# Layer-0 linear attention: the key sum over token tiles is formed on GpSimd before the ones-matmul, and the GpSimd trip order is rearranged to suit

A Trainium2 kernel in raw Bass, reviewed for correctness before it was run.

## The reference

~~~python
import numpy as np
import jax
import jax.numpy as jnp
def _softmax(x, axis=-1):
    return jax.nn.softmax(x, axis=axis)
def _gelu(x):
    return jax.nn.gelu(x, approximate=True)
def _silu(x):
    return jax.nn.silu(x)
def _sigmoid(x):
    return jax.nn.sigmoid(x)
def _layernorm(x, axis=-1, eps=1e-05):
    m = jnp.mean(x, axis=axis, keepdims=True)
    v = jnp.var(x, axis=axis, keepdims=True)
    return (x - m) / jnp.sqrt(v + eps)
def _scatter_add(tgt, idx, src, axis=0):
    return tgt.at[idx].add(src)
def _segment_sum(src, seg, n):
    return jax.ops.segment_sum(src, seg, n)
kernel_name = 'mk_seq_postln_d2_jaxref_r8_9c2f17'
def setup_inputs(seed: int=0):
    np.random.seed(seed)
    _w = jnp.asarray
    def _L0_attn_setup():
        import jax, jax.numpy as jnp
        import numpy as np
        H = 16
        KVH = 4
        D = 128
        HID = 256
        EPS = 1e-06
        GROUPS = H // KVH
        def elu_plus_one(x):
            return jax.nn.elu(x) + 1.0
        def _repeat_kv(x, b, s):
            x = x.reshape(b, s, KVH, 1, D)
            x = jnp.broadcast_to(x, (b, s, KVH, GROUPS, D))
            return x.reshape(b, s, H * D)
        def _split_heads(x, b, s, nh):
            return x.reshape(b, s, nh, D).transpose(0, 2, 1, 3)
        key = jax.random.key(seed)
        ks = jax.random.split(key, 8)
        s = 0.02
        return {'hidden_states': jax.random.normal(ks[0], (2, 512, HID), jnp.float32), 'Wq': jax.random.normal(ks[1], (H * D, HID), jnp.float32) * s, 'bq': jnp.zeros((H * D,), jnp.float32), 'Wk': jax.random.normal(ks[2], (KVH * D, HID), jnp.float32) * s, 'bk': jnp.zeros((KVH * D,), jnp.float32), 'Wv': jax.random.normal(ks[3], (KVH * D, HID), jnp.float32) * s, 'bv': jnp.zeros((KVH * D,), jnp.float32), 'Wo': jax.random.normal(ks[4], (HID, H * D), jnp.float32) * s}
    _L0_attn_in = _L0_attn_setup()
    def _L0_ffn_setup():
        import jax, jax.numpy as jnp
        import numpy as np
        B, T, D = (4, 128, 256)
        N, S, H = (8, 8, 8)
        ETA = 1.0
        key = jax.random.key(seed)
        ks = jax.random.split(key, 9)
        return {'x': jax.random.normal(ks[0], (B, T, D), jnp.float32), 'select_weight': jax.random.normal(ks[1], (N, D, S), jnp.float32) / D, 'select_mean_diff': jax.random.normal(ks[2], (N, D), jnp.float32) / D, 'imp_center': jax.random.normal(ks[3], (N,), jnp.float32), 'imp_slope': jax.random.normal(ks[4], (N,), jnp.float32) * 5.0, 'lora_update': jax.random.normal(ks[5], (N, D, H), jnp.float32) * 0.02, 'lora_degen': jax.random.normal(ks[6], (N, D, H), jnp.float32) * 0.02, 'bias_w': jax.random.normal(ks[7], (N, D), jnp.float32) * 0.02, 'debias_w': jax.random.normal(ks[8], (N, D), jnp.float32) * 0.02}
    _L0_ffn_in = _L0_ffn_setup()
    def _L1_attn_setup():
        import jax, jax.numpy as jnp
        import numpy as np
        D_MODEL = 256
        NUM_HEADS = 16
        HEAD_DIM = D_MODEL // NUM_HEADS
        key = jax.random.key(seed)
        ks = jax.random.split(key, 6)
        B, T = (4, 256)
        x = jax.random.normal(ks[0], (B, T, D_MODEL), dtype=jnp.float32)
        s = 1.0 / np.sqrt(D_MODEL)
        Wq = jax.random.normal(ks[1], (D_MODEL, D_MODEL), dtype=jnp.float32) * s
        Wk = jax.random.normal(ks[2], (D_MODEL, D_MODEL), dtype=jnp.float32) * s
        Wv = jax.random.normal(ks[3], (D_MODEL, D_MODEL), dtype=jnp.float32) * s
        Wo = jax.random.normal(ks[4], (D_MODEL, D_MODEL), dtype=jnp.float32) * s
        bo = jax.random.normal(ks[5], (D_MODEL,), dtype=jnp.float32) * 0.01
        return {'x': x, 'Wq': Wq, 'Wk': Wk, 'Wv': Wv, 'Wo': Wo, 'bo': bo}
    _L1_attn_in = _L1_attn_setup()
    def _L1_ffn_setup():
        import jax, jax.numpy as jnp
        import numpy as np
        B, S, H = (4, 256, 256)
        E = 8
        F = H // E
        TOPK = 2
        LORA_R = 16
        LORA_SCALE = 1.0
        key = jax.random.key(seed)
        ks = jax.random.split(key, 7)
        x = jax.random.normal(ks[0], (B, S, H), dtype=jnp.float32)
        G = jax.random.normal(ks[1], (H, E), dtype=jnp.float32)
        gate_w = jax.random.normal(ks[2], (E, F, H), dtype=jnp.float32) * np.float32(np.sqrt(2.0 / H))
        up_w = jax.random.normal(ks[3], (E, F, H), dtype=jnp.float32) * np.float32(np.sqrt(2.0 / H))
        down_w = jax.random.normal(ks[4], (E, H, F), dtype=jnp.float32) * np.float32(np.sqrt(2.0 / F))
        lora_A = jax.random.normal(ks[5], (E, LORA_R, H), dtype=jnp.float32) * np.float32(np.sqrt(2.0 / H))
        lora_B = jax.random.normal(ks[6], (E, H, LORA_R), dtype=jnp.float32) * np.float32(np.sqrt(2.0 / LORA_R))
        return {'x': x, 'G': G, 'gate_w': gate_w, 'up_w': up_w, 'down_w': down_w, 'lora_A': lora_A, 'lora_B': lora_B}
    _L1_ffn_in = _L1_ffn_setup()
    _d = {'L0_attn_hidden_states': _L0_attn_in['hidden_states'], 'L0_attn_Wq': _L0_attn_in['Wq'], 'L0_attn_bq': _L0_attn_in['bq'], 'L0_attn_Wk': _L0_attn_in['Wk'], 'L0_attn_bk': _L0_attn_in['bk'], 'L0_attn_Wv': _L0_attn_in['Wv'], 'L0_attn_bv': _L0_attn_in['bv'], 'L0_attn_Wo': _L0_attn_in['Wo'], 'L0_ffn_select_weight': _L0_ffn_in['select_weight'], 'L0_ffn_select_mean_diff': _L0_ffn_in['select_mean_diff'], 'L0_ffn_imp_center': _L0_ffn_in['imp_center'], 'L0_ffn_imp_slope': _L0_ffn_in['imp_slope'], 'L0_ffn_lora_update': _L0_ffn_in['lora_update'], 'L0_ffn_lora_degen': _L0_ffn_in['lora_degen'], 'L0_ffn_bias_w': _L0_ffn_in['bias_w'], 'L0_ffn_debias_w': _L0_ffn_in['debias_w'], 'L1_attn_Wq': _L1_attn_in['Wq'], 'L1_attn_Wk': _L1_attn_in['Wk'], 'L1_attn_Wv': _L1_attn_in['Wv'], 'L1_attn_Wo': _L1_attn_in['Wo'], 'L1_attn_bo': _L1_attn_in['bo'], 'L1_ffn_G': _L1_ffn_in['G'], 'L1_ffn_gate_w': _L1_ffn_in['gate_w'], 'L1_ffn_up_w': _L1_ffn_in['up_w'], 'L1_ffn_down_w': _L1_ffn_in['down_w'], 'L1_ffn_lora_A': _L1_ffn_in['lora_A'], 'L1_ffn_lora_B': _L1_ffn_in['lora_B']}
    _x0 = _d['L0_attn_hidden_states']
    _d['L0_attn_hidden_states'] = jax.random.normal(jax.random.fold_in(jax.random.key(seed), 1), (4, 512, 256), dtype=_x0.dtype)
    del _x0
    return _d
def reference(L0_attn_hidden_states, L0_attn_Wq, L0_attn_bq, L0_attn_Wk, L0_attn_bk, L0_attn_Wv, L0_attn_bv, L0_attn_Wo, L0_ffn_select_weight, L0_ffn_select_mean_diff, L0_ffn_imp_center, L0_ffn_imp_slope, L0_ffn_lora_update, L0_ffn_lora_degen, L0_ffn_bias_w, L0_ffn_debias_w, L1_attn_Wq, L1_attn_Wk, L1_attn_Wv, L1_attn_Wo, L1_attn_bo, L1_ffn_G, L1_ffn_gate_w, L1_ffn_up_w, L1_ffn_down_w, L1_ffn_lora_A, L1_ffn_lora_B):
    def _L0_attn_ref(hidden_states, Wq, bq, Wk, bk, Wv, bv, Wo):
        import jax, jax.numpy as jnp
        import numpy as np
        H = 16
        KVH = 4
        D = 128
        HID = 256
        EPS = 1e-06
        GROUPS = H // KVH
        def elu_plus_one(x):
            return jax.nn.elu(x) + 1.0
        def _repeat_kv(x, b, s):
            x = x.reshape(b, s, KVH, 1, D)
            x = jnp.broadcast_to(x, (b, s, KVH, GROUPS, D))
            return x.reshape(b, s, H * D)
        def _split_heads(x, b, s, nh):
            return x.reshape(b, s, nh, D).transpose(0, 2, 1, 3)
        b, s, _ = hidden_states.shape
        q = hidden_states @ Wq.T + bq
        k = hidden_states @ Wk.T + bk
        v = hidden_states @ Wv.T + bv
        k = _repeat_kv(k, b, s)
        v = _repeat_kv(v, b, s)
        q = _split_heads(q, b, s, H)
        k = _split_heads(k, b, s, H)
        v = _split_heads(v, b, s, H)
        sq = elu_plus_one(q)
        sk = elu_plus_one(k)
        kv = jnp.einsum('bhsd,bhse->bhde', sk, v)
        qkv = jnp.einsum('bhsd,bhde->bhse', sq, kv)
        k_sum = sk.sum(axis=2)
        norm = jnp.einsum('bhsd,bhd->bhs', sq, k_sum)
        attn = qkv / (norm[..., None] + EPS)
        attn = attn.transpose(0, 2, 1, 3).reshape(b, s, H * D)
        return attn @ Wo.T
    def _L0_ffn_ref(x, select_weight, select_mean_diff, imp_center, imp_slope, lora_update, lora_degen, bias_w, debias_w):
        import jax, jax.numpy as jnp
        import numpy as np
        B, T, D = (4, 128, 256)
        N, S, H = (8, 8, 8)
        ETA = 1.0
        x_diff = x[:, None, :, :] - select_mean_diff[None, :, None, :]
        x_diff = x_diff / jnp.linalg.norm(x_diff, axis=3, keepdims=True)
        cont = jnp.einsum('nds,bntd->bnts', select_weight, x_diff) ** 2
        score = cont.sum(axis=-1)
        gate = jax.nn.sigmoid(imp_slope[None, :, None] * (score - imp_center[None, :, None]))
        sel_scale = gate.max(axis=1)[..., None]
        sel_idx = gate.argmax(axis=1)
        debias = jnp.take(debias_w, sel_idx, axis=0)
        bias = jnp.take(bias_w, sel_idx, axis=0)
        upd = jnp.take(lora_update, sel_idx, axis=0)
        dgn = jnp.take(lora_degen, sel_idx, axis=0)
        x_debias = x - debias
        mod_x = jnp.einsum('btdh,btd->bth', upd, x_debias)
        degen_up = jnp.einsum('btdh,bth->btd', dgn, mod_x)
        mod_x_bias = ETA * (bias + degen_up)
        return (1.0 - sel_scale) * x + sel_scale * mod_x_bias
    def _L1_attn_ref(x, Wq, Wk, Wv, Wo, bo):
        import jax, jax.numpy as jnp
        import numpy as np
        D_MODEL = 256
        NUM_HEADS = 16
        HEAD_DIM = D_MODEL // NUM_HEADS
        B, T, D = x.shape
        H, hd = (NUM_HEADS, HEAD_DIM)
        q = (x @ Wq).reshape(B, T, H, hd).transpose(0, 2, 1, 3)
        k = (x @ Wk).reshape(B, T, H, hd).transpose(0, 2, 1, 3)
        v = (x @ Wv).reshape(B, T, H, hd).transpose(0, 2, 1, 3)
        logits = jnp.einsum('bhqd,bhkd->bhqk', q, k) / jnp.sqrt(jnp.float32(hd))
        weights = jax.nn.softmax(logits, axis=-1)
        ctx = jnp.einsum('bhqk,bhkd->bhqd', weights, v)
        ctx = jnp.transpose(ctx, (0, 1, 3, 2)).reshape(B, T, D)
        return ctx @ Wo + bo
    def _L1_ffn_ref(x, G, gate_w, up_w, down_w, lora_A, lora_B):
        import jax, jax.numpy as jnp
        import numpy as np
        B, S, H = (4, 256, 256)
        E = 8
        F = H // E
        TOPK = 2
        LORA_R = 16
        LORA_SCALE = 1.0
        scores = jax.nn.softmax(jnp.einsum('bsh,he->bse', x, G), axis=-1)
        value, indices = jax.lax.top_k(scores, TOPK)
        onehot = jax.nn.one_hot(indices, E, dtype=value.dtype)
        w = jnp.einsum('bsk,bske->bse', value, onehot)
        gate = jax.nn.silu(jnp.einsum('bsh,efh->bsef', x, gate_w))
        up = jnp.einsum('bsh,efh->bsef', x, up_w)
        gated = gate * up
        out = jnp.einsum('bsef,bse,ehf->bsh', gated, w, down_w)
        lr = jnp.einsum('bsh,erh->bser', x, lora_A)
        out = out + LORA_SCALE * jnp.einsum('bser,bse,ehr->bsh', lr, w, lora_B)
        return out
    x = L0_attn_hidden_states
    x = _layernorm(x + _L0_attn_ref(x, L0_attn_Wq, L0_attn_bq, L0_attn_Wk, L0_attn_bk, L0_attn_Wv, L0_attn_bv, L0_attn_Wo), axis=-1)
    x = _layernorm(x + _L0_ffn_ref(x, L0_ffn_select_weight, L0_ffn_select_mean_diff, L0_ffn_imp_center, L0_ffn_imp_slope, L0_ffn_lora_update, L0_ffn_lora_degen, L0_ffn_bias_w, L0_ffn_debias_w), axis=-1)
    x = _layernorm(x + _L1_attn_ref(x, L1_attn_Wq, L1_attn_Wk, L1_attn_Wv, L1_attn_Wo, L1_attn_bo), axis=-1)
    x = _layernorm(x + _L1_ffn_ref(x, L1_ffn_G, L1_ffn_gate_w, L1_ffn_up_w, L1_ffn_down_w, L1_ffn_lora_A, L1_ffn_lora_B), axis=-1)
    return x
_drawn_inputs = setup_inputs
def setup_inputs(seed=0):
    import zlib
    import numpy as np
    out = dict(_drawn_inputs(seed))
    spreads = {'L0_attn_bq': (0.0, 2.0), 'L0_attn_bk': (0.0, 2.0), 'L0_attn_bv': (0.0, 0.1)}
    factors = {'L0_attn_Wq': 49.291,
     'L0_attn_Wk': 34.366,
     'L0_ffn_select_weight': 64.0,
     'L0_ffn_select_mean_diff': 64.0,
     'L0_ffn_debias_w': 27.904}
    for name, (base, spread) in spreads.items():
        noise = np.random.default_rng([zlib.crc32(name.encode()), seed]).standard_normal(out[name].shape)
        drawn = base * np.exp(spread * noise) if base else spread * noise
        out[name] = jnp.asarray(drawn.astype(out[name].dtype))
    for name, factor in factors.items():
        out[name] = (out[name] * factor).astype(out[name].dtype)
    return out
~~~

## The kernel before

This version passed the check below.

Parts that the change does not touch are left out, as marked.

~~~python
from contextlib import ExitStack
import concourse.bass as bass
from concourse import mybir
F32 = mybir.dt.float32
F32R = mybir.dt.float32r
ALU = mybir.AluOpType
ACT = mybir.ActivationFunctionType
AX = mybir.AxisListType
P = 128
B, T, D = 4, 512, 256
KD = D // P
NT = T // P
LN_EPS = 1e-5
H0, G0, DH0 = 16, 4, 128
J0 = H0 // G0
DEN_EPS = 1e-6
ORDER0 = [(g, j) for j in range(J0) for g in range(G0)]
def split_passes(lhs_hi, lhs_lo, rhs_hi, rhs_lo):
    return [(lhs_lo, rhs_hi), (lhs_hi, rhs_lo), (lhs_hi, rhs_hi)]
def rows(x):
    return x.rearrange("b (c p h) d -> p (b c) (h d)", p=P, h=2)
def at_least(eng, sem, value):
    if not isinstance(value, int) or value > 0:
        eng.wait_ge(sem, value)
def tiles(x, b):
    return x[:, NT * b:NT * (b + 1), :] if isinstance(b, int) else x[:, bass.ds(NT * b, NT), :]
class Steps:
    def __init__(self, eng, sem, each, b):
        self.eng, self.sem, self.base, self.n = eng, sem, each * b, 0
    def __call__(self, *instructions):
        for ins in instructions:
            self.n += 1
            ins.then_inc(self.sem, 1)
        self.eng.wait_ge(self.sem, self.base + self.n)
MERGE_STEPS = 4
def merge_stats(dve, step, bn, tmp, mean_neg, var):
    half_n = D // 2
    mean_e, m2_e, mean_o, m2_o = (bn[:, :, i:i + 1] for i in (1, 2, 4, 5))
    dist, m2, dist2 = (tmp[:, :, i:i + 1] for i in range(3))
    step(dve.tensor_tensor(dist, mean_e, mean_o, ALU.subtract),
         dve.scalar_tensor_tensor(out=m2, in0=m2_e, scalar=2 * half_n * LN_EPS, in1=m2_o, op0=ALU.add, op1=ALU.add))
    step(dve.scalar_tensor_tensor(out=mean_neg, in0=dist, scalar=0.5, in1=mean_e, op0=ALU.mult, op1=ALU.subtract),
         dve.scalar_tensor_tensor(out=dist2, in0=dist, scalar=0.25, in1=dist, op0=ALU.mult, op1=ALU.mult))
    return dve.scalar_tensor_tensor(out=var, in0=m2, scalar=1 / (2 * half_n), in1=dist2, op0=ALU.mult, op1=ALU.add)
def layer0_attention(nc, a, xs, stats):
    with ExitStack() as ctx:
        def sb(name, shape, dt=F32):
            return ctx.enter_context(nc.sbuf_tensor(name, [P] + shape, dt))
        def ps(name):
            return ctx.enter_context(nc.psum_tensor(name, [P, 512], F32))
        def sem(name):
            return ctx.enter_context(nc.semaphore(name))
        wkv_hi, wkv_lo = sb("wkv_hi", [KD, 1024], F32R), sb("wkv_lo", [KD, 1024], F32R)
        wq_hi, wq_lo = sb("wq_hi", [KD, H0 * DH0], F32R), sb("wq_lo", [KD, H0 * DH0], F32R)
        wo = sb("wo0", [H0, D])
        bq, bq1, bq_neg = sb("bq", [H0]), sb("bq1", [H0]), sb("bq_neg", [H0])
        bk, bv = sb("bk", [512]), sb("bv", [512])
        ones = sb("ones0", [1])
        part_c, part_m = sb("part_c", [1]), sb("part_m", [1])
        pick_raw, pick = sb("pick_raw", [H0]), sb("pick", [H0], F32R)
        xT = sb("xT", [KD, T])
        xT_hi, xT_lo = sb("xT_hi", [KD, T], F32R), sb("xT_lo", [KD, T], F32R)
        zk, ek = sb("zk", [2, 512]), sb("ek", [2, 512])
        sk, v = sb("sk", [NT, 512]), sb("v0", [NT, 512])
        kvT = sb("kvT", [512])
        ksel = sb("ksel", [G0, J0, 32])
        eq = sb("eq", [3, T])
        sq = sb("sq", [H0, T])
        stage = sq[:, 0:12, :].rearrange("p (s c) n -> p s (c n)", s=3)
        den, rn = sb("den", [T]), sb("rn", [T])
        rn_c, rn_parts = sb("rn_c", [T], F32R), sb("rn_parts", [2, T], F32R)
        m_hi, m_lo = sb("m_hi", [4, 2 * D], F32R), sb("m_lo", [4, 2 * D], F32R)
        s_hi, s_lo = sb("s_hi", [2, T], F32R), sb("s_lo", [2, T], F32R)
        res = sb("res", [NT, D])
        bn, bn_tmp = sb("bn0", [NT, 6]), sb("bn0_tmp", [NT, 3])
        bank_a = [ps("bank_a0"), ps("bank_a1")]
        bank_q = [ps(f"bank_q{i}") for i in range(3)]
        bank_n = ps("bank_n")
        bank_y = ctx.enter_context(nc.psum_tensor("bank_y", [P, 2, 512], F32))
        bank_y4 = bank_y[:, :, :].rearrange("p a (t n) -> p (a t) n", t=2)
        ones_in, kv_bias_in, small_in = sem("ones_in"), sem("kv_bias_in"), sem("small_in")
        wo_in, x_in, xT_in = sem("wo_in"), sem("x_in"), sem("xT_in")
        stage_in = [sem(f"stage_in{s}") for s in range(3)]
        w_hi_ready, w_lo_ready = sem("w_hi_ready"), sem("w_lo_ready")
        setup_done = sem("setup_done")
        xT_hi_ready, xT_lo_ready = sem("xT_hi_ready"), sem("xT_lo_ready")
        k_done, v_done = sem("k_done"), sem("v_done")
        zk_ready, v_ready, ek_ready = sem("zk_ready"), sem("v_ready"), sem("ek_ready")
        ek_capped, sk_ready = sem("ek_capped"), sem("sk_ready")
        kvT_done, ksum_done, kvT_ready, ksel_ready = sem("kvT_done"), sem("ksum_done"), sem("kvT_ready"), sem("ksel_ready")
        q_done, eq_ready, eq_capped, sq_ready = sem("q_done"), sem("eq_ready"), sem("eq_capped"), sem("sq_ready")
        norm_done, den_ready, rn_ready, rn_c_ready, parts_ready = (
            sem("norm_done"), sem("den_ready"), sem("rn_ready"), sem("rn_c_ready"), sem("parts_ready"))
        m_done, m_hi_ready, m_lo_ready = sem("m_done"), sem("m_hi_ready"), sem("m_lo_ready")
        bc_done, scaled, s_hi_ready = sem("bc_done"), sem("scaled"), sem("s_hi_ready")
        s_lo_ready = [sem("s_lo_ready_even"), sem("s_lo_ready_odd")]
        y_done, res_ready, res_kept = sem("y_done"), sem("res_ready"), sem("res_kept")
        bn_ready, merge_step, stats_ready = sem("bn_ready"), sem("merge_step"), sem("stats_ready")
        W_STAGES = [("kv", None), ("q", 0), ("q", 1)]
        N_SMALL = 4
        PARTS_AT = 10
        MAP_AT = (4, 6, 14, 15)
        def w_parts(s):
            kind, k = W_STAGES[s]
            if kind == "kv":
                return wkv_hi[:, :, :].rearrange("p k n -> p (k n)"), wkv_lo[:, :, :].rearrange("p k n -> p (k n)")
            return wq_hi[:, k, :], wq_lo[:, k, :]
        block = ctx.enter_context(nc.Block())
        @block.sync
        def _(sp):
            sp.dma_start(stage[:, 0, :], a["wkvT0"]).then_inc(stage_in[0], 16)
            sp.dma_start(xT[:, :, :], a["xT"][:, 0]).then_inc(xT_in, 16)
            sp.dma_start(ones[:, :], a["ones"]).then_inc(ones_in, 16)
            for dst, name in ((bk, "bk"), (bv, "bv")):
                sp.dma_start(dst[:, :], a[name]).then_inc(kv_bias_in, 16)
            for k in range(KD):
                sp.dma_start(stage[:, 1 + k, :], a["wqT0"][:, k]).then_inc(stage_in[1 + k], 16)
            for dst, name in ((bq, "bq"), (pick_raw, "pick"), (part_c, "part_c"),
                              (part_m, "part_m")):
                sp.dma_start(dst[:, :], a[name]).then_inc(small_in, 16)
            sp.dma_start(wo[:, :, :], a["woT0"]).then_inc(wo_in, 16)
            sp.dma_start(xs[:, :, :].rearrange("p (c h) d -> p c (h d)", h=2), rows(a["x"])).then_inc(x_in, 16)
            with sp.Fori(0, B - 1) as b:
                after = sp.snap(b + 1)
                sp.wait_ge(xT_hi_ready, after)
                sp.wait_ge(xT_lo_ready, after)
                sp.dma_start(xT[:, :, :], a["xT"][:, bass.ds(after, 1)].rearrange("p o k n -> p (o k) n")).then_inc(xT_in, 16)
        @block.gpsimd
        def _(pool):
            pool.memset(ksel[:, :, :, :], 0.0).then_inc(setup_done, 1)
            def scaled_lo(b, n):
                pool.wait_ge(s_hi_ready, H0 * b + n + 1)
                at_least(pool, s_lo_ready[1], H0 // 2 * b + n // 2)
                pool.tensor_tensor(s_lo[:, 1, :], sq[:, n, :], s_hi[:, 1, :].bitcast(F32), ALU.subtract).then_inc(s_lo_ready[1], 1)
            def keep(b):
                pool.wait_ge(res_ready, b + 1)
                pool.wait_ge(s_lo_ready[1], H0 // 2 * (b + 1))
                pool.tensor_copy(tiles(xs, b), res[:, :, :]).then_inc(res_kept, 1)
            def body(b):
                for n in range(1, H0, 2):
                    if n == 1:
                        at_least(pool, res_kept, b)
                    scaled_lo(b, n)
                keep(b)
            body(0)
            with pool.Fori(1, B) as b:
                body(b)
        @block.tensor
        def _(pe):
            def key_value(b, t):
                tok = slice(t * P, (t + 1) * P)
                for part, (bank, done) in enumerate(((bank_a[0], k_done), (bank_a[1], v_done))):
                    if t == 0:
                        at_least(pe, m_lo_ready, 8 * b)
                    else:
                        pe.wait_ge((zk_ready, v_ready)[part], NT * b + t)
                    cols = slice(part * 512, (part + 1) * 512)
                    n = 0
                    for k in range(KD):
                        for lhs, rhs in split_passes(xT_hi[:, k, tok], xT_lo[:, k, tok], wkv_hi[:, k, cols], wkv_lo[:, k, cols]):
                            mm = pe.matmul(bank[:, :], lhs, rhs, start=n == 0, stop=n == 3 * KD - 1)
                            n += 1
                    mm.then_inc(done, 1)
            def state(b):
                pe.wait_ge(ones_in, 16)
                pe.wait_ge(v_ready, NT * b + NT)
                pe.wait_ge(sk_ready, NT * b + NT)
                for g in range(G0):
                    hd = slice(g * DH0, (g + 1) * DH0)
                    for t in range(NT):
                        mm = pe.matmul(bank_a[0][:, hd], v[:, t, hd], sk[:, t, hd], start=t == 0, stop=t == NT - 1)
                mm.then_inc(kvT_done, 1)
                for g in range(G0):
                    hd = slice(g * DH0, (g + 1) * DH0)
                    for t in range(NT):
                        mm = pe.matmul(bank_a[1][:, g:g + 1], sk[:, t, hd], ones[:, :], start=t == 0, stop=t == NT - 1)
                mm.then_inc(ksum_done, 1)
            def query(b, n):
                g, j = ORDER0[n]
                hd = slice((J0 * g + j) * DH0, (J0 * g + j + 1) * DH0)
                if n < 3:
                    at_least(pe, scaled, H0 * b)
                else:
                    pe.wait_ge(sq_ready, H0 * b + n - 2)
                i = 0
                for k in range(KD):
                    for lhs, rhs in split_passes(wq_hi[:, k, hd], wq_lo[:, k, hd], xT_hi[:, k, :], xT_lo[:, k, :]):
                        mm = pe.matmul(bank_q[n % 3][:, :], lhs, rhs, start=i == 0, stop=i == 3 * KD - 1)
                        i += 1
                mm.then_inc(q_done, 1)
            def norm(b, j):
                if j == 0:
                    pe.wait_ge(ksel_ready, b + 1)
                if j % 2 == 0:
                    at_least(pe, den_ready, 2 * b + j // 2)
                pe.wait_ge(sq_ready, H0 * b + G0 * (j + 1))
                for g in range(G0):
                    mm = pe.matmul(bank_n[32 * g:32 * g + 32, :], ksel[:, g, j, :], sq[:, G0 * j + g, :],
                                   start=j % 2 == 0, stop=j % 2 == 1)
                if j % 2 == 1:
                    mm.then_inc(norm_done, 1)
            def output_map(b, p):
                if p == 0:
                    pe.wait_ge(kvT_ready, b + 1)
                elif p == 1:
                    pe.wait_ge(ksel_ready, b + 1)
                else:
                    pe.wait_ge(m_lo_ready, 8 * b + p - 1)
                for i in range(2):
                    g, j = ORDER0[2 * p + i]
                    mm = pe.matmul(bank_a[p % 2][:, i * D:(i + 1) * D], kvT[:, g * DH0:(g + 1) * DH0], wo[:, J0 * g + j, :],
                                   start=True, stop=True)
                mm.then_inc(m_done, 1)
            def factor(b, n):
                g, j = ORDER0[n]
                h = J0 * g + j
                if n % (H0 // 2) == 0:
                    pe.wait_ge(parts_ready, 2 * b + n // (H0 // 2) + 1)
                if n < 3:
                    pe.wait_ge(sq_ready, H0 * b + H0 + n - 2)
                else:
                    pe.wait_ge(scaled, H0 * b + n - 2)
                pe.matmul(bank_q[(H0 + n) % 3][:, :], pick[:, h:h + 1].broadcast_to([P, P]), rn_parts[:, n // (H0 // 2), :],
                          start=True, stop=True).then_inc(bc_done, 1)
            def project(b, n):
                if n == 0:
# ... lines 227 to 231 left out
                m = (n // 2) % 4
                cols = slice((n % 2) * D, (n % 2 + 1) * D)
                for t in range(NT):
                    tok = slice(t * P, (t + 1) * P)
                    for i, (lhs, rhs) in enumerate(split_passes(s_hi[:, n % 2, tok], s_lo[:, n % 2, tok], m_hi[:, m, cols], m_lo[:, m, cols])):
                        mm = pe.matmul(bank_y4[:, t, :], lhs, rhs,
                                       start=n == 0 and i == 0 and t % 2 == 0, stop=n == H0 - 1 and i == 2,
                                       skip_group_check=True)
                mm.then_inc(y_done, 1)
            pe.wait_ge(w_lo_ready, 1)
            pe.wait_ge(w_hi_ready, 1)
            def body(b, first):
# ... lines 244 to 256 left out
                for n in range(3, H0):
# ... lines 258 to 260 left out
                    if n % G0 == 1 and n > G0:
                        norm(b, n // G0 - 1)
                pe.wait_ge(setup_done, 4)
                factor(b, 0)
                factor(b, 1)
                norm(b, J0 - 1)
                for n in range(H0):
# ... lines 268 to 270 left out
                    if n % 2 == 1 and n < 8:
                        output_map(b, 4 + n // 2)
            body(0, True)
            with pe.Fori(1, B) as b:
                body(b, False)
        @block.scalar
        def _(act):
# ... lines 278 to 281 left out
            def map_hi(b, p):
                act.wait_ge(m_done, 8 * b + p + 1)
                at_least(act, y_done, H0 * b + max(0, 2 * (p - 4) + 2))
                act.activation(m_hi[:, p % 4, :], bank_a[p % 2][:, :], ACT.Copy).then_inc(m_hi_ready, 1)
            def factor_hi(b, half_):
                act.wait_ge(rn_ready, 2 * (2 * b + half_ + 1))
# ... lines 288 to 300 left out
            def set_up():
                act.wait_ge(small_in, 16 * N_SMALL)
                act.activation(bq1[:, :], bq[:, :], ACT.Copy, bias=1.0).then_inc(setup_done, 1)
                act.activation(bq_neg[:, :], bq[:, :], ACT.Copy, scale=-1.0).then_inc(setup_done, 1)
                act.activation(pick[:, :], pick_raw[:, :], ACT.Copy).then_inc(setup_done, 1)
                act.wait_ge(setup_done, 4)
            def body(b, first, more):
                for t in range(NT):
                    act.wait_ge(zk_ready, NT * b + t + 1)
                    at_least(act, sk_ready, NT * b + max(0, t - 1))
                    act.activation(ek[:, t % 2, :], zk[:, t % 2, :], ACT.Relu, scale=-1.0).then_inc(ek_capped, 1)
                    act.wait_ge(ek_capped, NT * b + t + 1)
# ... lines 313 to 320 left out
                at_least(act, m_done, 8 * b)
                act.activation(kvT[:, :], bank_a[0][:, :], ACT.Copy).then_inc(kvT_ready, 1)
                for n in range(3, H0):
                    query_exp(b, n)
# ... lines 325 to 339 left out
            split_x(0)
            body(0, True, True)
            with act.Fori(1, B - 1) as b:
                body(b, False, True)
            body(B - 1, False, False)
        @block.vector
        def _(dve):
# ... lines 347 to 350 left out
            def finish_key(b, t):
                dve.wait_ge(ek_ready, NT * b + t + 1)
                dve.scalar_tensor_tensor(out=sk[:, t, :], in0=zk[:, t % 2, :], scalar=1.0, in1=ek[:, t % 2, :],
                                         op0=ALU.add, op1=ALU.max).then_inc(sk_ready, 1)
            def split_weights(s):
                dve.wait_ge(w_hi_ready, s + 1)
                hi, lo = w_parts(s)
                dve.tensor_tensor(lo, stage[:, s, :], hi.bitcast(F32), ALU.subtract).then_inc(w_lo_ready, 1)
            def key_value(b, last):
                for t in range(NT):
                    if t == 0:
                        at_least(dve, ksum_done, b)
                    else:
                        at_least(dve, sk_ready, NT * b + max(0, t - 1))
                    dve.wait_ge(k_done, NT * b + t + 1)
                    dve.tensor_tensor(zk[:, t % 2, :], bank_a[0][:, :], bk[:, :], ALU.add).then_inc(zk_ready, 1)
                    dve.wait_ge(v_done, NT * b + t + 1)
                    dve.tensor_tensor(v[:, t, :], bank_a[1][:, :], bv[:, :], ALU.add).then_inc(v_ready, 1)
                    if t > 0:
                        finish_key(b, t - 1)
                    if t == 1 and last:
                        residual(b - 1)
                    if t == 3 and not last:
                        split_weights(1)
                finish_key(b, NT - 1)
            def query(b, n):
# ... lines 377 to 379 left out
                dve.scalar_tensor_tensor(out=sq[:, n, :], in0=bank_q[n % 3][:, :], scalar=bq1[:, h:h + 1], in1=eq[:, n % 3, :],
                                         op0=ALU.add, op1=ALU.max).then_inc(sq_ready, 1)
            def map_lo(b, p):
                dve.wait_ge(m_hi_ready, 8 * b + p + 1)
                dve.tensor_tensor(m_lo[:, p % 4, :], bank_a[p % 2][:, :], m_hi[:, p % 4, :].bitcast(F32), ALU.subtract).then_inc(m_lo_ready, 1)
            def scaled_lo(b, n):
                dve.wait_ge(s_hi_ready, H0 * b + n + 1)
                dve.wait_ge(scaled, H0 * b + n + 1)
                dve.tensor_tensor(s_lo[:, 0, :], sq[:, n, :], s_hi[:, 0, :].bitcast(F32), ALU.subtract).then_inc(s_lo_ready[0], 1)
            def invert(b, half_):
                dve.wait_ge(norm_done, 2 * b + half_ + 1)
                dve.tensor_scalar(den[:, :], bank_n[:, :], DEN_EPS, None, ALU.add).then_inc(den_ready, 1)
            def invert_tokens(b, half_, i):
                dve.wait_ge(den_ready, 2 * b + half_ + 1)
                tok = slice(i * T // 2, (i + 1) * T // 2)
                dve.reciprocal(rn[:, tok], den[:, tok]).then_inc(rn_ready, 1)
            def parts(b, half_):
                dve.wait_ge(rn_c_ready, 2 * b + half_ + 1)
                at_least(dve, bc_done, H0 * b)
                dve.scalar_tensor_tensor(out=rn_parts[:, half_, :], in0=rn[:, :], scalar=part_m[:, 0:1], in1=rn_c[:, :].bitcast(F32),
                                         op0=ALU.mult, op1=ALU.add).then_inc(parts_ready, 1)
            def residual(b):
                dve.wait_ge(y_done, H0 * (b + 1))
                at_least(dve, res_kept, b)
                dve.wait_ge(x_in, 16)
                dve.tensor_tensor(res[:, :, :], bank_y4, tiles(xs, b), ALU.add).then_inc(res_ready, 1)
            def residual_stats(b):
                dve.wait_ge(res_ready, b + 1)
# ... lines 408 to 410 left out
                merge_stats(dve, Steps(dve, merge_step, MERGE_STEPS, b), bn, bn_tmp,
                            tiles(stats, b)[:, :, 0:1], tiles(stats, b)[:, :, 1:2]).then_inc(stats_ready, 1)
            def body(b, last, more):
                key_value(b, last)
                if not last:
                    split_weights(2)
                    dve.wait_ge(setup_done, 4)
                    dve.wait_ge(small_in, 16 * N_SMALL)
                at_least(dve, s_hi_ready, H0 * b)
                for i in range(2):
                    at_least(dve, s_lo_ready[i], H0 // 2 * b)
                for n in range(3):
                    query(b, n)
                dve.wait_ge(ksum_done, b + 1)
                at_least(dve, norm_done, 2 * b)
                for g in range(G0):
                    dst = ksel[:, g, :, :].rearrange("p j c -> p (j c)")
                    for r in range(2):
                        cp = dve.tensor_copy(dst[:, 4 * r:4 * r + 3 * 33 + 1:33], bank_a[1][:, g:g + 1].broadcast_to([P, J0]))
                cp.then_inc(ksel_ready, 1)
                for n in range(3, H0):
                    query(b, n)
                    if n == 7 and last:
                        residual_stats(b - 1)
                    if n == PARTS_AT:
# ... lines 436 to 459 left out
            dve.wait_ge(kv_bias_in, 32)
            body(0, False, True)
            with dve.Fori(1, B - 1) as b:
                body(b, True, True)
            body(B - 1, True, False)
            residual(B - 1)
            residual_stats(B - 1)
# ... lines 467 to 469 left out
Z_MIN = -85.0
H1, DH1 = 16, 16
SCALE1 = DH1 ** -0.5
ROWS_S = 3 * DH1
ROWS_ST = ROWS_S + 2
SUBS = 16
LEAD = 6
SLOTS = 8
E1, F1, R1 = 8, 32, 16
WA = E1 * F1 + E1 * R1
WB = E1 * F1
W1 = WA + WB + E1
def tile(x, b, t):
    return x[:, NT * b + t, :] if isinstance(b, int) else x[:, bass.ds(NT * b + t, 1), :].rearrange("p o n -> p (o n)")
def by_tile(x):
    return x[:, :].rearrange("p (t o) -> p t o", o=1)
# ... lines 486 to 489 left out
def update_attention_experts(nc, a, xs, stats, out):
    with ExitStack() as ctx:
        def sb(name, shape, dt=F32, parts=P):
            return ctx.enter_context(nc.sbuf_tensor(name, [parts] + shape, dt))
        def sem(name):
            return ctx.enter_context(nc.semaphore(name))
        ident, ones = sb("ident", [P]), sb("ones1", [P])
        fw, md = sb("fw", [KD, W0]), sb("md", [KD, 2 * E0])
        fprod, fconst = sb("fprod", [KD, W0]), sb("fconst", [W0])
# ... lines 499 to 509 left out
        gt = {n: sb(f"gt_{n}", [NT, E0]) for n in (
            "score", "dist", "rdist", "rel", "cent", "z", "zc", "e", "e1", "gate", "eq", "key", "pick", "w")}
        gmax, kmax, keep = sb("gmax", [NT]), sb("kmax", [NT]), sb("keep", [NT])
        hm = sb("hm", [NT, U0])
        hmT = sb("hmT", [T], parts=U0)
# ... lines 515 to 536 left out
        scratch = nc.dram_tensor("scratch_qk", (4, 2, DH1, P // DH1, T), F32, kind="Internal").ap()
        side = ctx.enter_context(nc.psum_tensor("side", [P, 2, 512], F32))
        side4 = side[:, :, :].rearrange("p a (t n) -> p (a t) n", t=2)
        bank_s = [ctx.enter_context(nc.psum_tensor(f"bank_s{i}", [P, 512], F32)) for i in range(2)]
        bank_st = [ctx.enter_context(nc.psum_tensor(f"bank_st{i}", [P, 512], F32)) for i in range(2)]
        bank_c = ctx.enter_context(nc.psum_tensor("bank_c", [P, 512], F32))
        bank_t = ctx.enter_context(nc.psum_tensor("bank_t", [P, 512], F32))
# ... lines 544 to 570 left out
        CONSTS = [(ident, "ident"), (ones, "ones_pp"), (fw, "fw"), (md, "md"), (slope, "slope"), (center, "center"),
                  (rank, "rank"), (down0, "down0"), (wo, "wo1"), (bo, "bo")]
        def whole(t):
            return t[tuple(slice(None) for _ in t.shape)]
        block = ctx.enter_context(nc.Block())
        @block.sync
        def _(sp):
# ... lines 578 to 582 left out
            def load_stack(b, half_):
                heads = slice(8 * half_, 8 * half_ + 8)
                for stack, i, pair_rows, single_rows in ((qs, 2 * half_, 0, 2 * DH1), (ks, 2 * half_ + 1, DH1, 0)):
                    sp.wait_ge(scratch_out[i % 2], 64 * b + 32 * (half_ + 1))
# ... lines 587 to 593 left out
            def store(b):
                sp.wait_ge(x_ready[4], NT * (b + 1))
                dst = out.rearrange("b (c p h) d -> b p c (h d)", p=P, h=2)
                dst = dst[b] if isinstance(b, int) else dst[bass.ds(b, 1)].rearrange("o p c n -> (o p) c n")
                sp.dma_start(dst, xk[:, :, :].rearrange("p (c h) d -> p c (h d)", h=2)).then_inc(stored, 16)
            def body(b, front, back):
# ... lines 600 to 609 left out
                if back:
                    store(b - 1)
                else:
                    sp.wait_ge(st_done, 64 * (b + 1))
            sp.dma_start(raw[:, 0:KD * 3 * D], a["wqkv1"]).then_inc(raw_in[0], 16)
# ... lines 615 to 622 left out
            shift(0, 0)
            body(0, True, False)
            with sp.Fori(1, B - 1) as b:
                body(b, True, True)
            body(B - 1, False, True)
            store(B - 1)
            sp.wait_ge(stored, 16 * B + 16)
        @block.gpsimd
        def _(pool):
            def rstd(i, b):
                pool.wait_ge(var_ready[i], b + 1)
                pool.tensor_tensor(ln[i]["rstd"][:, :], ln[i]["var"][:, :], half[:, 0:NT], ALU.pow).then_inc(rstd_ready[i], 1)
                pool.wait_ge(rstd_ready[i], b + 1)
                pool.tensor_tensor(ln[i]["shift"][:, :], ln[i]["mean_neg"][:, :], ln[i]["rstd"][:, :], ALU.mult).then_inc(shift_ready[i], 1)
            def keep_x2(b):
                pool.wait_ge(x2T_done, b + 1)
                pool.tensor_tensor(tiles(xs, b), xf[:, :, :], over_tiles(bo[:, :]), ALU.add).then_inc(x2_kept, 1)
            def body(b, front, back):
                if back:
# ... lines 642 to 645 left out
                if back:
                    rstd(4, b - 1)
            pool.memset(half[:, :], -0.5).then_inc(half_ready, 1)
            pool.wait_ge(half_ready, 1)
            pool.tensor_tensor(rstd1[:, :].rearrange("p (t o) -> p t o", o=1), stats[:, :, 1:2], half[:, :].rearrange("p (t o) -> p t o", o=1), ALU.pow).then_inc(rstd1_ready, 1)
            pool.wait_ge(rstd1_ready, 1)
            pool.memset(v[:, :, :, :], 0.0).then_inc(zeros_ready, 1)
            pool.wait_ge(zeros_ready, 1)
            pool.memset(v[:, :, :, DH1:DH1 + 1], 1.0).then_inc(v_ones_ready, 1)
            pool.wait_ge(v_ones_ready, 1)
            pool.memset(ks[32:64, :, :].bitcast(F32), 1.0).then_inc(k_ones_ready, 1)
            pool.wait_ge(k_ones_ready, 1)
            pool.wait_ge(consts_in, 16 * len(CONSTS))
            rstd(2, 0)
            keep_x2(0)
            body(0, True, False)
            with pool.Fori(1, B - 1) as b:
                body(b, True, True)
            body(B - 1, False, True)
            rstd(3, B - 1)
            rstd(4, B - 1)
        @block.tensor
        def _(pe):
# ... lines 669 to 689 left out
            def update(b):
                pe.wait_ge(hmT_ready, b + 1)
                for t in range(NT):
                    mm = pe.matmul(side4[:, t, :], hmT[:, t * P:(t + 1) * P], down0[:, :], start=True, stop=True)
                mm.then_inc(up_done, 1)
            def turn_x2(b, after):
# ... lines 696 to 698 left out
            def query_key(b, parts):
# ... lines 700 to 702 left out
                for i in parts:
                    if i >= 2:
                        pe.wait_ge(qk_lo_ready, 4 * b + i - 1)
                    first = (i % 2) * D + (i // 2) * P
                    cols = slice(first, first + P)
                    n = 0
                    for k in range(KD):
# ... lines 710 to 713 left out
            def value(b):
                for i in range(2):
                    for t in (2 * i, 2 * i + 1):
                        tok = slice(t * P, (t + 1) * P)
                        n = 0
                        for k in range(KD):
# ... lines 720 to 723 left out
            def score(b, h, t):
# ... lines 725 to 728 left out
                pe.matmul(bank_s[u % 2][:, :], qs[0:ROWS_S, h, t * P:(t + 1) * P], ks[0:ROWS_S, h, :],
                          start=True, stop=True).then_inc(s_done, 1)
            def turn_max(b, g, after):
                pe.wait_ge(max_ready, 64 * b + 16 * (g + 1))
# ... lines 733 to 736 left out
            def turned_score(b, s, j):
# ... lines 738 to 742 left out
                pe.matmul(bank_st[u % 2][:, :], ks[0:ROWS_ST, h, kt * P:(kt + 1) * P], qs[0:ROWS_ST, h, :],
                          start=True, stop=True).then_inc(st_done, 1)
            def context(b, s):
                g, kt = divmod(s, 4)
# ... lines 747 to 785 left out
            def turn_logits(b):
                pe.wait_ge(lgT_ready, b + 1)
                for t in range(NT):
                    mm = pe.matmul(bank_t[:, t * E1:(t + 1) * E1], lgT[:, t * P:(t + 1) * P], ident[0:E1, 0:E1], start=True, stop=True)
                mm.then_inc(lg_done, 1)
            def expert_in(b, t, after):
                at_least(pe, *after)
                tok = slice(t * P, (t + 1) * P)
                for i, cols in enumerate((slice(0, WA), slice(WA, WA + WB))):
                    n = 0
                    for k in range(KD):
# ... lines 797 to 800 left out
            def turn_hidden(b, thirds):
                if 0 in thirds:
                    pe.wait_ge(hid_ready, NT * (b + 1))
                else:
                    pe.wait_ge(hidT_ready, 2 * b + 1)
                for c in thirds:
# ... lines 807 to 822 left out
            def body(b, front, back):
                for s in range(SUBS):
# ... lines 825 to 833 left out
                    if s in (5, 9, 13):
                        turn_context(b, s // 4 - 1, after=(rel_ready, b) if s == 9 and back else (sh_lo_ready, 4 * b + s // 4 + 1))
                    if s in (2, 6, 10):
                        turn_max(b, s // 4 + 1, after=(cx_ready, 4 * b + s // 4))
# ... lines 838 to 843 left out
                    if s == 3 and back:
                        out_project(b - 1, after=(pr_ready, b + 2) if front else (v_ready, 2 * (b + 1)))
                    if s == 4 and front:
                        turn_hm(b + 1, after=(r3_ready, b) if back else (pr_ready, b + 2))
                    if s == 5 and front:
                        update(b + 1)
                    if s == 6 and back:
                        turn_x3(b - 1, after=(r2_ready, NT * (b + 2)) if front else (r3_ready, b))
                    if s == 7 and front:
                        turn_x2(b + 1, after=(x3T_lo_ready, b) if back else (r2_ready, NT * (b + 2)))
# ... lines 854 to 1044 left out
        def _(dve):
            def normalize_x1(b):
                if not isinstance(b, int) or b > 0:
                    dve.wait_ge(x2_kept, b)
                for t in range(NT):
                    dve.tensor_scalar(xf[:, t, :], tile(xs, b, t), tile(stats, b, t)[:, 0:1],
                                      rstd1[:, NT * b + t:NT * b + t + 1] if isinstance(b, int) else rstd1[:, bass.ds(NT * b + t, 1)],
                                      ALU.add, ALU.mult).then_inc(x1_ready, 1)
            def first_max(step, values, key, eq, mask, top, ktop):
                step(dve.tensor_reduce(top[:, :], values, AX.X, ALU.max))
# ... lines 1055 to 1058 left out
            GATE_STEPS = (6, 9)
# ... lines 1060 to 1097 left out
            def add_update(b):
                dve.wait_ge(up_done, b + 1)
                for t in range(NT):
                    dve.scalar_tensor_tensor(out=xf[:, t, :], in0=xf[:, t, :], scalar=keep[:, t:t + 1], in1=side4[:, t, :],
                                             op0=ALU.mult, op1=ALU.add).then_inc(r2_ready, 1)
            def x2T_rest(b):
                dve.wait_ge(x2T_hi_ready, b + 1)
# ... lines 1105 to 1118 left out
            def maxima(b, h, ts):
# ... lines 1120 to 1122 left out
                for t in ts:
                    u = 4 * h + t
                    dve.wait_ge(s_done, 64 * b + u + 1)
                    dve.tensor_reduce(nmax[:, g, t, j:j + 1], bank_s[u % 2][:, :], AX.X, ALU.max, negate=True).then_inc(max_ready, 1)
            def shift_lo(b, g):
                dve.wait_ge(sh_hi_ready, 4 * b + g + 1)
# ... lines 1129 to 1140 left out
            def add_attention(b):
                dve.wait_ge(wo_done, b + 1)
                dve.wait_ge(x2_kept, b + 1)
                dve.wait_ge(stored, 16 * b + 16)
                dve.tensor_tensor(xk[:, :, :], side4, tiles(xs, b), ALU.add).then_inc(r3_ready, 1)
            def x3T_rest(b):
                dve.wait_ge(x3T_hi_ready, b + 1)
                dve.tensor_tensor(x3T_lo[:, :, :], side[:, :, :], x3T_hi[:, :, :].bitcast(F32), ALU.subtract).then_inc(x3T_lo_ready, 1)
            def hidden(b, t):
# ... lines 1150 to 1157 left out
                dve.scalar_tensor_tensor(out=sg[:, :], in0=th[:, t % 2, :], scalar=1.0, in1=side[:, 0, 0:E1 * F1],
                                         op0=ALU.add, op1=ALU.mult).then_inc(sg_ready, 1)
                dve.wait_ge(uw_ready, NT * b + t + 1)
                dve.wait_ge(sg_ready, NT * b + t + 1)
                dve.tensor_tensor(hid[:, t, 0:E1 * F1], uw[:, :], sg[:, :], ALU.mult).then_inc(hid_ready, 1)
            ROUTE_STEPS = (1, 8, 7)
# ... lines 1164 to 1187 left out
            def add_experts(b):
                dve.wait_ge(down_done, b + 1)
                dve.tensor_tensor(xk[:, :, :], side4, xk[:, :, :], ALU.add).then_inc(r4_ready, 1)
            def pair(b, s, ts, front):
                if s + LEAD < H1:
# ... lines 1193 to 1288 left out
def program(nc, a, out):
    with ExitStack() as ctx:
        xs = ctx.enter_context(nc.sbuf_tensor("xs", [P, B * NT, D], F32))
        stats = ctx.enter_context(nc.sbuf_tensor("stats", [P, B * NT, 2], F32))
# ... lines 1293 to 1337 left out
def kernel(**inputs):
# ... lines 1339 to 1343 left out
    aps = {k: nc.dram_tensor(f"in_{k}", v.shape, F32, kind="ExternalInput").ap() for k, v in arrays.items()}
    out = nc.dram_tensor("out", (B, T, D), F32, kind="ExternalOutput").ap()
# ... lines 1346 to 1349 left out
~~~

## The change

The key sum used in the attention normaliser took sixteen fp32 matmuls per batch, one for each key head and token tile. Now GpSimd adds the four `sk` token tiles into `sk_sum` as they become ready, and TensorE needs only one ones-matmul per key head. To make the sum available early in each trip, `keep` for the previous batch moves behind `sum_keys` of the current one, and the last `keep` runs after the loop. New waits order the running sum on GpSimd and hand it to TensorE.

~~~diff
--- before.py
+++ after.py
@@ -61,8 +61,9 @@
         xT = sb("xT", [KD, T])
         xT_hi, xT_lo = sb("xT_hi", [KD, T], F32R), sb("xT_lo", [KD, T], F32R)
         zk, ek = sb("zk", [2, 512]), sb("ek", [2, 512])
         sk, v = sb("sk", [NT, 512]), sb("v0", [NT, 512])
+        sk_sum = sb("sk_sum", [512])
         kvT = sb("kvT", [512])
         ksel = sb("ksel", [G0, J0, 32])
         eq = sb("eq", [3, T])
         sq = sb("sq", [H0, T])
@@ -86,8 +87,9 @@
         xT_hi_ready, xT_lo_ready = sem("xT_hi_ready"), sem("xT_lo_ready")
         k_done, v_done = sem("k_done"), sem("v_done")
         zk_ready, v_ready, ek_ready = sem("zk_ready"), sem("v_ready"), sem("ek_ready")
         ek_capped, sk_ready = sem("ek_capped"), sem("sk_ready")
+        sk_sum_step = sem("sk_sum_step")
         kvT_done, ksum_done, kvT_ready, ksel_ready = sem("kvT_done"), sem("ksum_done"), sem("kvT_ready"), sem("ksel_ready")
         q_done, eq_ready, eq_capped, sq_ready = sem("q_done"), sem("eq_ready"), sem("eq_capped"), sem("sq_ready")
         norm_done, den_ready, rn_ready, rn_c_ready, parts_ready = (
             sem("norm_done"), sem("den_ready"), sem("rn_ready"), sem("rn_c_ready"), sem("parts_ready"))
@@ -135,17 +137,28 @@
             def keep(b):
                 pool.wait_ge(res_ready, b + 1)
                 pool.wait_ge(s_lo_ready[1], H0 // 2 * (b + 1))
                 pool.tensor_copy(tiles(xs, b), res[:, :, :]).then_inc(res_kept, 1)
-            def body(b):
+            def sum_keys(b):
+                at_least(pool, ksum_done, b)
+                for t in range(1, NT):
+                    pool.wait_ge(sk_ready, NT * b + t + 1)
+                    at_least(pool, sk_sum_step, (NT - 1) * b + t - 1)
+                    pool.tensor_tensor(sk_sum[:, :], sk[:, 0, :] if t == 1 else sk_sum[:, :], sk[:, t, :], ALU.add).then_inc(sk_sum_step, 1)
+            def body(b, last):
+                sum_keys(b)
+                if last:
+                    keep(b - 1)
+                pool.wait_ge(sk_sum_step, (NT - 1) * (b + 1))
                 for n in range(1, H0, 2):
                     if n == 1:
                         at_least(pool, res_kept, b)
                     scaled_lo(b, n)
-                keep(b)
-            body(0)
+            pool.wait_ge(setup_done, 1)
+            body(0, False)
             with pool.Fori(1, B) as b:
-                body(b)
+                body(b, True)
+            keep(B - 1)
         @block.tensor
         def _(pe):
             def key_value(b, t):
                 tok = slice(t * P, (t + 1) * P)
@@ -169,12 +182,11 @@
                     hd = slice(g * DH0, (g + 1) * DH0)
                     for t in range(NT):
                         mm = pe.matmul(bank_a[0][:, hd], v[:, t, hd], sk[:, t, hd], start=t == 0, stop=t == NT - 1)
                 mm.then_inc(kvT_done, 1)
+                pe.wait_ge(sk_sum_step, (NT - 1) * (b + 1))
                 for g in range(G0):
-                    hd = slice(g * DH0, (g + 1) * DH0)
-                    for t in range(NT):
-                        mm = pe.matmul(bank_a[1][:, g:g + 1], sk[:, t, hd], ones[:, :], start=t == 0, stop=t == NT - 1)
+                    mm = pe.matmul(bank_a[1][:, g:g + 1], sk_sum[:, g * DH0:(g + 1) * DH0], ones[:, :], start=True, stop=True)
                 mm.then_inc(ksum_done, 1)
             def query(b, n):
                 g, j = ORDER0[n]
                 hd = slice((J0 * g + j) * DH0, (J0 * g + j + 1) * DH0)
~~~

## The check

The check is the build for the chip, then a run in the instruction-level simulator with its race detector on. The run must end, and the outputs must be finite and agree with the reference within bounds. The ways it can end:

A. it passes
B. a data race: two accesses to the same memory (SBUF, PSUM or DRAM) that nothing orders, a PSUM bank conflict among them
C. a semaphore race: a wait that different increments can meet, or an increment or clear that is not ordered with a wait and can change what the wait sees
D. deadlock or hang: instructions wait on each other for ever, whether the build finds the cycle, the simulator stops, or the run times out
E. NaN or inf turns up in an output or on the way
F. wrong values: finite, but they differ from the reference by more than the check allows
G. a read of memory that was never written or still holds another tile's data, or an access out of bounds
H. the build refuses the kernel: no space, an operand or instruction that the hardware rules do not allow, or a check of the builder such as low-precision accumulation
I. the chip stops the program with an error

## The review, before the run

**`setup_done` (least trust).** The change adds `pool.wait_ge(setup_done, 1)` ahead of `body(0, False)`, evidently to wait for the `ksel` memset.
- That semaphore has four increments from two engines. GpSimd adds one with `pool.memset(ksel...)`, and ScalarE adds three in `set_up()` for `bq1`, `bq_neg` and `pick`.
- Every earlier visible wait asks for 4, the full count, so it did not matter which increment came first. A wait for 1 is met by either the memset or ScalarE's first activation.
- `set_up()` waits only for `small_in` before its first increment. DVE needs `setup_done` at 4 before its first `query`, and that comes before it waits for `ksum_done`. So `set_up()` has to run without anything that follows from `sum_keys`.
- Nothing visible orders ScalarE's increments after GpSimd's wait. The call site of `set_up()` is left out, but every plausible place is in the first key phase, where nothing depends on GpSimd.
- In practice the memset should win, since ScalarE waits for DMAs. The data would survive either way, because `sum_keys` does not touch `ksel` and the users of `ksel` wait for 4 or for `ksel_ready`. The ambiguity is still one that a detector of semaphore races reports. Elsewhere the code avoids it: `s_lo_ready` is split in two because DVE and GpSimd both produce.

**`sk_sum`.** Written by GpSimd, read by PE.
- RAW and WAW between adds: `at_least(pool, sk_sum_step, (NT - 1) * b + t - 1)` gives 3b, 3b+1, 3b+2. Safe.
- PE waits for `(NT - 1) * (b + 1)`, which is 3, 6, 9, 12. GpSimd makes three increments per trip, 12 in all. Safe.
- WAR: `at_least(pool, ksum_done, b)` holds the next trip's first add until PE has read the previous sum. Safe.

**`sk`.** The add at t waits for `sk_ready` at 4b+t+1, so t=1 covers tiles 0 and 1. DVE overwrites `sk` only after `at_least(dve, ksum_done, b)`. `ksum_done` now follows PE's wait on all three adds, so GpSimd's reads are covered transitively.

**PSUM `bank_a[1]`.** `v_ready` at 4b+4 still frees the bank, and DVE reads it after `ksum_done`. Four start/stop matmuls go to separate columns. Each start clears bits but not data, and nothing accumulates later, as the Trainium skill's page "PSUM — Partial Sum Buffer" describes. The earlier version also opened four groups in turn here. Safe.

**`res`, `xs`, `res_kept`.**
- `keep(b - 1)` in trips 1 to 3 and `keep(B - 1)` at the end make four increments, as before.
- DVE's `residual(b)` waits for `res_kept` at b, which `keep(b - 1)` supplies in trip b.
- GpSimd's own wait for `res_kept` at n == 1 comes after that `keep`. Safe.

**Deadlock.**
- `sum_keys(b)` at t=1 needs `finish_key(b, 1)`, which follows `residual(b - 1)` on DVE.
- `residual(b - 1)` needs `y_done` at 16b and `res_kept` at b-1. GpSimd supplied what both need in trip b-1: the odd `s_lo` tiles and `keep(b - 2)`.
- PE's wait in `state(b)` needs only adds whose inputs DVE has already been able to produce. No cycle.

**Space and dtypes.** The visible layer-0 buffers plus `xs` and `stats` come to about 205.5 kB per partition. With 2,048 bytes more that is about 207.6 kB, under the budget of about 208 KiB (about 212,800 bytes). One semaphore is added to roughly 48 in this layer. The add and the matmul stay fp32, and GpSimd touches only SBUF.

**Numerics.** Four tiles are added before the partition reduction. Only fp32 rounding order changes.

**Indices.** `b - 1` as a loop expression in `tiles` and in waits already occurs on DVE through `residual(b - 1)`.

Chances: A 0.25, B 0.04, C 0.62, D 0.03, E 0.01, F 0.01, G 0.01, H 0.02, I 0.01.

Forecast: C.

## The result

The version failed with a semaphore race.

~~~text
SemaphoreRace: Activation (I-1355) increments semaphore 111:setup_done from 1 to 2 and is not ordered after Pool (I-85)'s wait for it >= 1, which can be met by Pool (I-83) (incremented it to 1) and also by this update: on hardware the wait may pass after either.
~~~

## The repair

A later version passed the same check. Against the failing version:

~~~diff
--- before.py
+++ after.py
@@ -147,19 +147,18 @@
             def body(b, last):
                 sum_keys(b)
                 if last:
                     keep(b - 1)
                 pool.wait_ge(sk_sum_step, (NT - 1) * (b + 1))
                 for n in range(1, H0, 2):
                     if n == 1:
                         at_least(pool, res_kept, b)
                     scaled_lo(b, n)
-            pool.wait_ge(setup_done, 1)
             body(0, False)
             with pool.Fori(1, B) as b:
                 body(b, True)
             keep(B - 1)
         @block.tensor
         def _(pe):
             def key_value(b, t):
                 tok = slice(t * P, (t + 1) * P)
                 for part, (bank, done) in enumerate(((bank_a[0], k_done), (bank_a[1], v_done))):
~~~

## Why

**The fault.** The change puts `pool.wait_ge(setup_done, 1)` in front of `body(0, False)` on GpSimd. `setup_done` is not GpSimd's own semaphore. Its visible increments are four:
- one on `pool.memset(ksel[:, :, :, :], 0.0).then_inc(setup_done, 1)`;
- three on ScalarE in `set_up()`, for `bq1`, `bq_neg` and `pick`.

A wait for 1 on such a semaphore says only that at least one of the four has come. It does not say that the memset has.

**How the message arises.** The simulator ran the memset first: "met by Pool (I-83) (incremented it to 1)". Pool's wait is I-85. The update "from 1 to 2" is Activation I-1355, so it is ScalarE's first increment, which in code order is the `bq1` activation.

The message's complaint is that this update is not ordered after the wait. In `set_up()`, whose call site is left out, the code before it is `act.wait_ge(small_in, 16 * N_SMALL)`, which SP's DMAs satisfy and GpSimd does not. The tool found no order by any other path. The arithmetic is then 0 + 1 = 1 by either producer, so the wait may pass while the memset is still unfinished.

The other visible waits on `setup_done`, on TensorE, ScalarE and VectorE, ask for 4. That is the full count, so every increment must arrive and their order does not matter.

**The repair.** It deletes that one line and changes nothing else, and the result passes. This is a cure, because the wait protected nothing visible:
- `sum_keys` and `scaled_lo` read `sk`, `sk_sum`, `sq` and `s_hi`, and write `sk_sum` and `s_lo`. `keep` copies `res` to `xs`. None of them touches `ksel`.
- VectorE's copies into `ksel` come after `dve.wait_ge(setup_done, 4)`.
- TensorE's `norm` reads `ksel` after `pe.wait_ge(ksel_ready, b + 1)`.

So the memset stays ordered before every visible use of its result.

The rest of the change has nothing to do with the failure: `sk_sum`, `sk_sum_step`, the shorter `state`, and `keep` moved behind `sum_keys`. The passing version keeps all of it.

**Not settled.** Nothing shows what the wait was meant to guard. Waiting for 4, or giving the memset a semaphore of its own (with the waits for 4 lowered to 3 and VectorE, which writes `ksel`, waiting for the new one as well), should also remove the ambiguity; neither was run.

## On a chip

By the visible code, this instance should do no harm to data on a chip: if the wait passed before the memset finished, GpSimd would only start work that does not touch `ksel`, and the users of `ksel` still wait for 4 or for `ksel_ready`. The ambiguity itself is real, since the tool says that on hardware the wait may pass after either update. It would do harm if the code behind the wait needed the memset's result.

## The review in hindsight

The review named the line, the semaphore and the letter. The deciding step was to count the producers: "That semaphore has four increments from two engines", and then to see that "A wait for 1 is met by either the memset or ScalarE's first activation." It also separated the race from the data correctly, noting that `sum_keys` does not touch `ksel`.

One inference was weaker than it reads: "So `set_up()` has to run without anything that follows from `sum_keys`." VectorE's wait for 4 does precede its wait for `ksum_done`. But `sum_keys` needs only `sk_ready`, which VectorE supplies in `key_value`, ahead of that wait for 4. So `set_up()` could in principle have stood behind a wait that follows from `sum_keys` without a deadlock, and would then have been ordered after GpSimd's wait. What carried the forecast was the other sentence, that nothing visible orders ScalarE's increments after the wait, and the tool confirmed it.

## What to carry to other kernels

When a wait is added on an existing semaphore, list every instruction that increments it, on every engine. If more than one engine does, a wait below the full count is suspect: check whether the other increments are ordered after the wait. Then ask which later access the wait protects: if there is none, no other engine's ordering rests on the wait, and the increments it counts all come from compute instructions, as here, it can be deleted, as in the passing version. That the intended producer usually comes first does not help, for the tool rejected this wait in a run in which the memset did come first.
